# A change to a kernel

A Trainium2 kernel in raw Bass. Each change is traced through the code before it is run; then its result is given, and at the end why.

## The inputs

From the reference program:

~~~python
kernel_name = 'mk_gnn_preln_d2_gnn_r8_443d4d'
~~~

The reference program's inputs, by name, type and shape:

~~~text
x: float32 [6250, 256]
src: int32 [106250]
dst: int32 [106250]
edge_attr_4: float32 [106250, 4]
edge_attr_8: float32 [106250, 8]
node_vec1: float32 [6250, 1]
L0_gnn_sc_w0: float32 [64, 64]
L0_gnn_sc_w1: float32 [64, 64]
L0_gnn_lin1_w0: float32 [64, 64]
L0_gnn_lin1_w1: float32 [64, 64]
L0_gnn_fc_w1: float32 [8, 64]
L0_gnn_fc_w2: float32 [64, 256]
L0_gnn_lin2_w00: float32 [64, 64]
L0_gnn_lin2_w01: float32 [64, 64]
L0_gnn_lin2_w10: float32 [64, 64]
L0_gnn_lin2_w11: float32 [64, 64]
L1_gnn_W1: float32 [256, 256]
L1_gnn_att_src1: float32 [4, 64]
L1_gnn_att_dst1: float32 [4, 64]
L1_gnn_b1: float32 [256]
L1_gnn_W2: float32 [256, 256]
L1_gnn_att_src2: float32 [4, 64]
L1_gnn_att_dst2: float32 [4, 64]
L1_gnn_b2: float32 [256]
~~~

## The kernel

This version passes the check below. Parts that the changes do not touch are left out, as marked.

~~~python
import math
from contextlib import ExitStack
import concourse.bass as bass
from concourse import mybir
F32 = mybir.dt.float32
I32 = mybir.dt.int32
BF16 = mybir.dt.bfloat16
ALU = mybir.AluOpType
ACT = mybir.ActivationFunctionType
AX = mybir.AxisListType
P = 128
NODES, EDGES, FEAT = 6250, 106250, 256
MUL, HEADS, HID = 64, 4, 64
BLOCKS = -(-NODES // P)
TILES = -(-EDGES // P)
PAIRS = -(-TILES // 2)
STEPS = PAIRS + BLOCKS - 1
SLOTS = 2 * STEPS
CHUNKS = -(-TILES // P)
ROWS = CHUNKS * P
SLOT_CHUNKS = -(-SLOTS // P)
SLOT_COLS = SLOT_CHUNKS * P
GROUP = 16
GROUPS = SLOTS // GROUP
HEAD = HID + 1
SUMS = HEADS * HEAD
ROW = SUMS + HEADS
RING = 8
SCORED = 32
SCORED_GROUPS = SLOTS // SCORED
STEPS_IN = SCORED // 2
HALF = SCORED // 2
SELS = 4
# ... lines 34 to 48 left out
def run_all(n, unroll, body):
    for k in range(n):
        body(k, k % unroll)
def run_ahead(eng, n, ahead, body, unroll=2):
    def both(k, u):
        ahead(k + 1, (u + 1) % unroll)
        body(k, u)
# ... lines 56 to 58 left out
def peeled(k, unroll):
    return isinstance(k, int) and k < unroll
def run_stages(eng, n, unroll, bodies):
# ... lines 62 to 66 left out
    lo = -(-(depth + unroll) // unroll) * unroll
# ... lines 68 to 76 left out
    def __init__(self, eng, sem, per=0):
        self.eng, self.sem, self.per, self.base, self.n = eng, sem, per, 0, 0
# ... lines 79 to 84 left out
def build(nc, a, out):
    ctx = ExitStack()
    with ctx:
# ... lines 88 to 90 left out
        def sem(name):
            names[name] = names.get(name, 0) + 1
            held = s.phase.enter_context(nc.semaphore(f"{name}_{names[name]}"))
            s.phase_sems.append(held)
            return held
# ... lines 96 to 101 left out
        def swdge(name, n, counts):
            if name not in s.sent:
                s.sent[name] = [[ctx.enter_context(nc.semaphore(f"{name}{i}")), 0] for i in range(n)]
            before = [(x[0], x[1]) for x in s.sent[name]]
# ... lines 106 to 110 left out
        s.sb, s.sem, s.dram = sb, sem, dram
        s.y_rows = dram("y_rows", (BLOCKS * P, FEAT))
# ... lines 113 to 120 left out
        s.iota = sb("iota", [P, P])
# ... lines 122 to 124 left out
        s.dst_x = sb("dst_x", [P, SLOT_COLS])
        s.last_x = sb("last_x", [P, SLOT_COLS])
        s.blk = sb("blk", [1, SLOT_COLS], I32)
# ... lines 128 to 132 left out
        s.idx = sb("idx", [P, 2, SCORED], I32)
# ... lines 134 to 137 left out
        s.sums = s.z[:, BLOCKS * FEAT:BLOCKS * (FEAT + ROW)]
        s.arena = sb("arena", [P, 2 * SCORED * ROW])
        s.big_ring = s.arena[:, :].rearrange("p (r f) -> p r f", f=ROW)
        s.work = s.arena[:, 0:4096]
        s.ring = s.arena[:, 4096:4096 + RING * FEAT].rearrange("p (r f) -> p r f", f=FEAT)
        s.wk = s.arena[:, 6144:8192]
        s.e8 = s.arena[:, 8192:8192 + 2 * P].rearrange("p (u e) -> p u e", u=2)
        s.h2 = s.arena[:, 8448:8448 + 4 * P].rearrange("p (q a e) -> p q a e", q=2, a=2)
        s.eq = s.arena[:, 8960:8960 + 4 * P].rearrange("p (b k n) -> p b k n", b=2, k=2)
        s.edge_x = s.arena[:, 9472:9472 + 4 * SLOT_COLS].rearrange("p (c s) -> p c s", c=4)
        s.i8 = sb("i8", [P, 2], I32)
        s.w8 = sb("w8", [P, 8 * P])
        s.w2 = sb("w2", [P, FEAT])
        s.ps = ctx.enter_context(nc.psum_tensor("ps", [P, 8, 512], F32))
# ... lines 152 to 171 left out
def setup(nc, s, a):
# ... lines 173 to 183 left out
    def part(n, dt=F32, shape=None):
# ... lines 185 to 199 left out
    last = part(SLOT_COLS, F32, by_e)
# ... lines 201 to 223 left out
    with nc.Block() as block:
        @block.sync
        def _(sp):
            with nc.allow_non_contiguous_dma(reason="896 words, once"):
                sp.dma_start(last_i.unsqueeze(2), a["dst_rows"].rearrange("(c p) e -> p c e", p=P)[:, :, P - 1:P]).then_inc(last_in, 16)
# ... lines 229 to 233 left out
            sp.dma_start(s.blk[:, :], s.block_line.rearrange("n o -> o n")).then_inc(got_blk, 16)
# ... lines 235 to 237 left out
            sp.dma_start(s.keep_line[0:SLOT_COLS, :].rearrange("(c p) o -> c (p o)", p=P), rows2[0:SLOT_CHUNKS, 0:P]).then_inc(line_st, 16)
            sp.dma_start(s.keep_line[SLOT_COLS:SLOT_COLS + P, :].rearrange("n o -> o n"), d1[0:1, 0, :]).then_inc(line_st, 16)
            sp.wait_ge(line_st, 32)
            sp.dma_start(nextk[0:SLOT_CHUNKS, :], s.keep_line[1:SLOT_COLS + 1, :].rearrange("(c p) o -> c (p o)", p=P)).then_inc(got_next, 16)
# ... lines 242 to 246 left out
            for n in range(6):
                sp.dma_start(lines[n], base6[0:SLOT_CHUNKS, n, :].rearrange("c (g s) -> c g s", s=SCORED)).then_inc(put, 16)
# ... lines 249 to 252 left out
        def _(pool):
            step = Chain(pool, pl)
            pool.iota(io_f, [[1, P]], base=0, channel_multiplier=0).then_inc(iotas, 1)
            pool.iota(io_p, [[1, 1]], base=0, channel_multiplier=1).then_inc(iotas, 1)
            pool.iota(j_i, [[64, SLOT_CHUNKS]], base=0, channel_multiplier=0).then_inc(iotas, 1)
            pool.iota(jg_i, [[8, GROUPS]], base=0, channel_multiplier=0).then_inc(iotas, 1)
# ... lines 259 to 262 left out
            for dst, src, got in ((sd, a["sd_rows"], g_sd), (prev, a["prev_rows"], g_sd), (e4, a["ea4_rows"], g_e4)):
                for c in range(SLOT_CHUNKS):
                    pool.indirect_dma_start(out=dst[:, c, :], out_offset=None, in_=src,
                                            in_offset=bass.IndirectOffsetOnAxis(ap=t_slot[:, c:c + 1], axis=0)).then_inc(got, 16)
        @block.vector
        def _(dve):
# ... lines 269 to 282 left out
            half, odd, p16, p8odd, p_and7 = (pf[:, n:n + 1] for n in range(5))
            v.tensor_copy(oddb, odd.broadcast_to([P, P])).then_inc(oddb_ok, 1)
# ... lines 285 to 333 left out
            v.tensor_scalar(flat(npost), flat(npost), -1.0, BIG, ALU.add, ALU.mult).then_inc(seg_ok, 1)
# ... lines 335 to 351 left out
            v.memset(by_s(D)[:, :, SCORED - 1:SCORED], -BIG).then_inc(rep_ok, 1)
            dve.wait_ge(next_t, 1)
            v.tensor_scalar(last[:, :, P - 1], s.ps[:, 3, 2 * P:2 * P + SLOT_CHUNKS], -1.0, 1.0, ALU.mult, ALU.add).then_inc(last_ok, 1)
# ... lines 355 to 383 left out
        def _(act):
            for c in range(SLOT_CHUNKS):
# ... lines 386 to 388 left out
                nc.scalar.activation(s.edge_x[:, :, c * P:(c + 1) * P],
                                     s.ps[:, 4 + c % 2, :].rearrange("p (q e) -> p q e", e=P), ACT.Copy).then_inc(ev, 1)
# ... lines 391 to 393 left out
def norm_stats(nc, s, x=None):
    dv, var_ok, sd_ok, x_ok = (s.sem(n) for n in ("dve_step", "var_ok", "sd_ok", "x_ok"))
    var = s.stat[:, :, 1]
    six = s.wk[:, 0:BLOCKS * 6].rearrange("p (k q) -> p k q", q=6)
    with nc.Block() as block:
        if x is not None:
            @block.sync
            def _(sp):
                sp.dma_start(s.xr, x.rearrange("(k p) f -> p k f", p=P)).then_inc(x_ok, 16)
        @block.vector
        def _(dve):
            step = Chain(dve, dv)
            if x is not None:
                dve.wait_ge(x_ok, 16)
# ... lines 408 to 416 left out
            nc.vector.scalar_tensor_tensor(s.nmr[:, :], s.stat[:, :, 0], -1.0, s.rstd[:, :], ALU.mult, ALU.mult)
# ... lines 418 to 421 left out
def normed(nc, s, dst, k, split):
    kw = dict(bias=s.nmr[:, bass.ds(k, 1)], scale=s.rstd[:, bass.ds(k, 1)])
    row = s.xr[:, bass.ds(k, 1), :].rearrange("p o f -> p (o f)")
    if not split:
        return nc.scalar.activation(dst, row, ACT.Relu, **kw)
    nc.scalar.activation(dst[:, 0:MUL], row[:, 0:MUL], ACT.Relu, **kw)
    return nc.scalar.activation(dst[:, MUL:].rearrange("p (c u) -> p u c", c=3),
                                row[:, MUL:].rearrange("p (u c) -> p u c", c=3), ACT.Relu, **kw)
def project(nc, s, src_of, src_ready, src_used, widths, t_ok, t_sb, mm_ok, mm_used, hT):
    def pe_tile(pe):
        def transpose(k, u):
            pe.wait_ge(src_ready, k + 1)
            if not peeled(k, 2):
# ... lines 435 to 438 left out
        def multiply(k, u):
            pe.wait_ge(t_sb, k + 1)
            if not peeled(k, 2):
                pe.wait_ge(mm_used, k - 1)
            for out, parts in widths(u):
                for n, (half, w) in enumerate(parts):
                    last = nc.tensor.matmul(out, hT[:, u, half, :], w, start=(n == 0), stop=(n == len(parts) - 1))
            last.then_inc(mm_ok, 1)
        return transpose, multiply
    def copy_t(dve, k, u):
        dve.wait_ge(t_ok, k + 1)
        if not peeled(k, 2):
            dve.wait_ge(mm_ok, k - 1)
        nc.vector.tensor_copy(hT[:, u, :, :].rearrange("p h n -> p (h n)"), s.ps[:, u, 0:FEAT]).then_inc(t_sb, 1)
    return pe_tile, copy_t
def conv_nodes(nc, s, a):
    wt, wz, hc_ok, t_ok, t_sb, mm_ok, mm_used, y_ok = (s.sem(n) for n in
        ("weights", "weights_zero", "hc_ok", "t_ok", "t_sb", "mm_ok", "mm_used", "y_ok"))
    stored = [s.sem("y_stored") for _ in range(2)]
    dv, sc_ok = s.sem("dve_step"), s.sem("scales")
    wk = s.work
# ... lines 460 to 463 left out
    res_stored = s.sem("res_stored")
    w = s.wk[:, 0:512].rearrange("p (h f) -> p h f", h=2)
    lo, hi = slice(0, MUL), slice(MUL, P)
# ... lines 467 to 469 left out
    with nc.Block() as block:
        @block.sync
        def _(sp):
            sp.wait_ge(wz, 1)
            for h in range(2):
                for n, (rows, name) in enumerate(((lo, "lin1_w1" if h else "lin1_w0"), (hi, "lin1_w1"),
                                                  (lo, "sc_w1" if h else "sc_w0"), (hi, "sc_w1"))):
                    sp.dma_start(w[rows, h, n * MUL:(n + 1) * MUL], a[name]).then_inc(wt, 16)
            def tile(k, u):
                sp.wait_ge(y_ok, k + 1)
                sp.dma_start(s.y_rows[bass.ds(k * P, P), :], ysb[:, u, :]).then_inc(stored[u], 16)
                sp.wait_ge(mm_used, k + 1)
                sp.dma_start(s.res_rows[bass.ds(k * P, P), :], s.xr[:, bass.ds(k, 1), :].rearrange("p o f -> p (o f)")).then_inc(res_stored, 16)
            run_tiles(sp, BLOCKS, 2, tile)
            sp.wait_ge(res_stored, 16 * BLOCKS)
            for u in range(2):
                sp.wait_ge(stored[u], 16 * ((BLOCKS + 1 - u) // 2))
        @block.scalar
        def _(act):
            def tile(k, u):
                if not peeled(k, 2):
                    act.wait_ge(t_ok, k - 1)
                normed(nc, s, hc[:, u, :], k, True).then_inc(hc_ok, 1)
            run_tiles(act, BLOCKS, 2, tile)
        @block.tensor
        def _(pe):
            pe.wait_ge(wt, 16 * 8)
            run_ahead(pe, BLOCKS, *pe_tile(pe))
        @block.vector
        def _(dve):
            step = Chain(dve, dv)
            nc.vector.memset(s.wk[:, 0:512], 0.0).then_inc(wz, 1)
            step(nc.vector.tensor_scalar(ain, s.acol[:, :], IN_SCALE, None, ALU.mult))
            step(nc.vector.tensor_scalar(aself, s.acol[:, :], IN_SCALE * SELF_SCALE, None, ALU.mult))
            def tile(k, u):
                dve.wait_ge(mm_ok, k + 1)
                if not peeled(k, 2):
                    dve.wait_ge(stored[u], (k - u) * 8)
                ps = s.ps[:, 2 + u, :]
                nc.vector.tensor_scalar(ysb[:, u, :].rearrange("p (h f) -> p h f", h=2),
                                        ps.rearrange("p (h g f) -> p h g f", h=2, g=2)[:, :, 0, :],
                                        ain[:, bass.ds(k, 1)], None, ALU.mult).then_inc(y_ok, 1)
                row = s.xr[:, bass.ds(k, 1), :].rearrange("p o f -> p (o f)")
                vec = row[:, MUL:].rearrange("p (u c) -> p c u", c=3)
                sc = aself[:, bass.ds(k, 1)]
                nc.vector.scalar_tensor_tensor(row[:, 0:MUL], ps[:, 128:192], sc, row[:, 0:MUL], ALU.mult, ALU.add)
                nc.vector.scalar_tensor_tensor(vec[:, 0, :], ps[:, 192:256], sc, vec[:, 0, :], ALU.mult, ALU.add)
                nc.vector.scalar_tensor_tensor(vec[:, 1:3, :], ps[:, 384:512].rearrange("p (c u) -> p c u", c=2), sc,
                                               vec[:, 1:3, :], ALU.mult, ALU.add).then_inc(mm_used, 1)
            run_ahead(dve, BLOCKS, lambda k, u: copy_t(dve, k, u), tile)
def pool_wait(pool, s, sem, value):
# ... lines 521 to 556 stand in the diff
            sp.wait_ge(wz, 2)
            for n in range(GROUP):
                sp.dma_start(w8[8 * n:8 * n + 8, n // 2, n % 2 * 64:n % 2 * 64 + 64], a["fc_w1"]).then_inc(wt, 16)
            for h in range(2):
# ... lines 561 to 663 stand in the diff
            v.memset(s.w8[:, :], 0.0).then_inc(wz, 1)
# ... lines 665 to 724 stand in the diff
    loaded = [s.sem("res_loaded") for _ in range(2)]
    res = s.work[:, 0:512].rearrange("p (u f) -> p u f", u=2)
    zT = s.work[:, 512:1536].rearrange("p (u q n) -> p u q n", u=2, q=4)
    aout = s.work[:, 1536:1536 + BLOCKS]
    zb = s.work[:, 2048:3072].rearrange("p (u f) -> p u f", u=2)
    zc, kept = s.sem("z_copied"), s.sem("kept")
    w = s.wk[:, 0:1024].rearrange("p (q f) -> p q f", q=4)
    parts = [("lin2_w00", 0), ("lin2_w11", 1), ("lin2_w11", 2), ("lin2_w11", 3),
             ("lin2_w10", 1), ("lin2_w10", 2), ("lin2_w10", 3), ("lin2_w01", 0)]
    with nc.Block() as block:
        @block.sync
        def _(sp):
            sp.wait_ge(wz, 1)
            for n, (name, o) in enumerate(parts):
                sp.dma_start(w[n % 2 * 64:n % 2 * 64 + 64, n // 2, o * MUL:(o + 1) * MUL], a[name]).then_inc(wt, 16)
            def tile(k, u):
                if not peeled(k, 2):
                    sp.wait_ge(x_ok, k - 1)
                sp.dma_start(res[:, u, :], s.res_rows[bass.ds(k * P, P), :]).then_inc(loaded[u], 16)
                if not peeled(k, 2):
                    keep(k - 2)
            def keep(k):
                sp.dma_start(s.res_rows[bass.ds(k * P, P), :], s.xr[:, bass.ds(k, 1), :].rearrange("p o f -> p (o f)")).then_inc(kept, 16)
            run_tiles(sp, BLOCKS, 2, tile)
            for k in range(BLOCKS - 2, BLOCKS):
                sp.wait_ge(x_ok, k + 1)
                keep(k)
            sp.wait_ge(kept, 16 * BLOCKS)
        @block.tensor
        def _(pe):
            pe.wait_ge(w_ok, 1)
            def transpose(k, u):
                pe.wait_ge(zc, k + 1)
                if not peeled(k, 2):
                    pe.wait_ge(t_sb, k - 1)
                for q in range(4):
                    last = nc.tensor.transpose(s.ps[:, u, q * P:(q + 1) * P], zb[:, u, q * P:(q + 1) * P], s.ident[:, :])
                last.then_inc(t_ok, 1)
            def multiply(k, u):
                pe.wait_ge(t_sb, k + 1)
                if not peeled(k, 2):
                    pe.wait_ge(x_ok, k - 1)
                for q in range(4):
                    last = nc.tensor.matmul(s.ps[:, 2 + u, 0:FEAT], zT[:, u, q, :], w[:, q, :], start=(q == 0), stop=(q == 3))
# ... lines 769 to 771 left out
        def _(act):
            def tile(k, u):
                if not peeled(k, 2):
                    act.wait_ge(t_ok, k - 1)
                nc.scalar.activation(zb[:, u, :], s.z[:, bass.ds(k * 512, 512)], ACT.Copy).then_inc(zc, 1)
            run_tiles(act, BLOCKS, 2, tile)
        @block.vector
        def _(dve):
            v = nc.vector
            step = Chain(dve, dv)
            v.memset(s.wk[:, 0:1024], 0.0).then_inc(wz, 1)
            step(v.tensor_scalar(aout, s.acol[:, :], AGG_SCALE, None, ALU.mult))
            dve.wait_ge(wt, 16 * 8)
            v.tensor_scalar(w[64:128, 3, 0:MUL], w[64:128, 3, 0:MUL], 1.0 / math.sqrt(3.0), None, ALU.mult).then_inc(w_ok, 1)
            def copy_t(k, u):
                dve.wait_ge(t_ok, k + 1)
                if not peeled(k, 2):
                    dve.wait_ge(mm_ok, k - 1)
                v.tensor_copy(zT[:, u, :, :].rearrange("p q n -> p (q n)"), s.ps[:, u, :]).then_inc(t_sb, 1)
            def tile(k, u):
# ... lines 792 to 795 left out
                ps = s.ps[:, 2 + u, 0:FEAT]
                dve.wait_ge(zc, k + 1)
                v.scalar_tensor_tensor(row[:, 0:MUL], ps[:, 0:MUL], sc, res[:, u, 0:MUL], ALU.mult, ALU.add)
                v.scalar_tensor_tensor(row[:, MUL:].rearrange("p (u c) -> p c u", c=3), ps[:, MUL:].rearrange("p (c u) -> p c u", c=3), sc,
                                       res[:, u, MUL:].rearrange("p (u c) -> p c u", c=3), ALU.mult, ALU.add).then_inc(x_ok, 1)
            run_ahead(dve, BLOCKS, copy_t, tile)
def gat_nodes(nc, s, a):
    names = "wt prep_t prep_sb prep_mm prep_ok in_ok t_ok t_sb mm_ok mm_used dve_step one_ok att_z"
    q = {n: s.sem(n) for n in names.split()}
    stored = [s.sem("h_stored") for _ in range(2)]
    wk = s.work
    hc = wk[:, 0:512].rearrange("p (u f) -> p u f", u=2)
    hT = wk[:, 512:1024].rearrange("p (u h n) -> p u h n", u=2, h=2)
    hrow = wk[:, 1024:1024 + 2 * ROW].rearrange("p (u f) -> p u f", u=2)
# ... lines 810 to 813 left out
    with nc.Block() as block:
# ... lines 815 to 824 left out
        def _(act):
            def tile(k, u):
                if not peeled(k, 2):
# ... lines 828 to 836 left out
        def _(dve):
# ... lines 838 to 841 left out
            def evacuate(k, u):
                dve.wait_ge(q["mm_ok"], k + 1)
                if not peeled(k, 2):
                    dve.wait_ge(stored[u], (k - u) * 8)
                ps = s.ps[:, 2 + u, :]
                v.tensor_copy(hrow[:, u, 0:SUMS].rearrange("p (h f) -> p h f", h=HEADS)[:, :, 0:HID],
                              ps[:, 0:FEAT].rearrange("p (h f) -> p h f", h=HEADS))
                v.tensor_copy(hrow[:, u, SUMS:ROW], ps[:, FEAT:FEAT + HEADS])
                v.tensor_copy(s.asd[:, bass.ds(k, 1), :].rearrange("p o h -> p (o h)"), ps[:, FEAT:FEAT + 8]).then_inc(q["mm_used"], 1)
            run_ahead(dve, BLOCKS, lambda k, u: copy_t(dve, k, u), evacuate)
class attention_weights:
# ... lines 853 to 858 left out
    def load(self, sp):
        q, a, nc = self.q, self.a, self.nc
        sp.dma_start(self.all[:, :, 0:FEAT], a["W" + self.name].rearrange("(h p) f -> p h f", p=P)).then_inc(q["wt"], 16)
        sp.wait_ge(q["att_z"], 1)
        with nc.allow_non_contiguous_dma(reason="512 words, once"):
            for n, kind in enumerate(("src", "dst")):
                for h in range(HEADS):
                    sp.dma_start(self.att[h % 2 * 64:h % 2 * 64 + 64, h // 2, n * 4 + h:n * 4 + h + 1],
                                 a[f"att_{kind}{self.name}"][h:h + 1, :].rearrange("o c -> c o")).then_inc(q["wt"], 16)
    def multiply(self, pe):
        q, s, nc = self.q, self.s, self.nc
        pe.wait_ge(q["wt"], 16 * 9)
# ... lines 871 to 880 left out
    def place(self, dve):
# ... lines 882 to 886 left out
        v.tensor_copy(self.all[:, :, FEAT:FEAT + 8], s.ps[:, 5, 0:16].rearrange("p (h f) -> p h f", h=2)).then_inc(q["prep_ok"], 1)
def gat_edges(nc, s, h_rows):
    idx_ok, parts_ok, hot_ok, look_ok, own_ok, asc_ok, tr_ok, scan_ok, max_ok, maxT_ok = (s.sem(n) for n in
        ("idx_ok", "parts_ok", "hot_ok", "look_ok", "own_ok", "asc_ok", "tr_ok", "scan_ok", "max_ok", "maxT_ok"))
    diff_ok, ex_ok, tail_ok, fall_ok, f_ok, f1_ok, scale_ok, factor_ok, zero_ok = (s.sem(n) for n in
        ("diff_ok", "ex_ok", "tail_ok", "fall_ok", "f_ok", "f1_ok", "scale_ok", "factor_ok", "zero_ok"))
    abs_ok, sel_ok, msg_ok, agg_ok, z_ok, dv, up_ok = (s.sem(n) for n in
        ("abs_ok", "sel_ok", "msg_ok", "agg_ok", "z_ok", "dve_step", "up_ok"))
    seg_in, lin_in, lo_in = ([s.sem(n) for _ in range(2)] for n in ("seg_in", "lin_in", "lo_in"))
    turns = [(SCORED_GROUPS + 1 - u) // 2 for u in range(2)]
    got = s.swdge("got_h", 2, [t * SCORED * 16 for t in turns])
    ring = s.big_ring
    o = [0]
    def part(n, dt=F32):
# ... lines 901 to 903 left out
    sel = part(SELS * 2 * P).rearrange("p (b k n) -> p b k n", b=SELS, k=2)
# ... lines 905 to 927 left out
    ps = s.ps
    bank = [0, 1, 6, 7]
# ... lines 930 to 934 left out
    with nc.Block() as block:
        @block.gpsimd
        def _(pool):
            def gather(g, u):
                pool_wait(pool, s, idx_ok, g + 1)
                for n in range(SCORED):
                    if n % 2 == 0 and not peeled(g, 2):
                        pool_wait(pool, s, agg_ok, (g - 2) * STEPS_IN + n // 2 + 1)
                    pool.indirect_dma_start(out=ring[:, u * SCORED + n, :], out_offset=None, in_=h_rows,
                                            in_offset=bass.IndirectOffsetOnAxis(ap=s.idx[:, u, n:n + 1], axis=0)).then_inc(got[u][0], 16)
            run_all(SCORED_GROUPS, 2, gather)
        @block.sync
        def _(sp):
            lo_lines = s.lo_rows.rearrange("(t k) e -> t (k e)", k=HALF)
            def load(g, u):
                for i in range(2):
                    if not (isinstance(g, int) and g == 0):
                        sp.wait_ge(hot_ok, (g - 1) * 2 + i + 1)
                    sp.dma_start(lo_bc[:, i, :], lo_lines[bass.ds(g * 2 + i, 1), :].broadcast_to([P, HALF * P])).then_inc(lo_in[i], 16)
                if not peeled(g, 2):
                    sp.wait_ge(max_ok, g - 1)
                for h in range(HEADS):
                    sp.dma_start(seg[h * SCORED:(h + 1) * SCORED, u, :, :].rearrange("p t e -> p (t e)"),
                                 s.seg_rows[bass.ds(g * SCORED, SCORED), :]).then_inc(seg_in[u], 16)
                if not peeled(g, 2):
                    sp.wait_ge(f1_ok, g - 1)
                sp.dma_start(lin[:, u, :, :].rearrange("p t n -> p (t n)"), s.line_rows[bass.ds(g, 1), :].broadcast_to([P, 6 * SCORED])).then_inc(lin_in[u], 16)
            run_all(SCORED_GROUPS, 2, load)
        @block.scalar
        def _(act):
            def stage(g, u):
                nc.scalar.activation(s.idx[:, u, :], s.src_x[:, bass.ds(g * SCORED, SCORED)], ACT.Copy).then_inc(idx_ok, 1)
            def own(g, u):
                act.wait_ge(look_ok, (g + 1) * STEPS_IN)
                nc.scalar.activation(x3[:, 2, :], ps[:, 2, 0:P], ACT.Copy)
                nc.scalar.activation(ad, ps[:, 2, P:2 * P], ACT.Copy).then_inc(own_ok, 1)
            def source(g, u, more):
                act.wait_ge(got[u][0], ((g - u) * 8 + 16) * SCORED + got[u][1])
                if not (isinstance(g, int) and g == 0):
                    act.wait_ge(fall_ok, g)
                nc.scalar.activation(heads(x3[:, 1, :]), ring[:, u * SCORED:(u + 1) * SCORED, SUMS:ROW].rearrange("p s h -> p h s"), ACT.Copy).then_inc(asc_ok, 1)
                if more:
                    stage(g + 2, u)
            def exps(g, u):
                act.wait_ge(diff_ok, g + 1)
                if not peeled(g, 2):
                    act.wait_ge(msg_ok, (g - 1) * STEPS_IN)
# ... lines 982 to 985 left out
            def distance(g, q):
                pair = g * STEPS_IN + q
                if not (isinstance(g, int) and g == 0 and q < 2):
                    act.wait_ge(sel_ok, pair - 1)
# ... lines 990 to 992 left out
            def select(g, q):
                pair = g * STEPS_IN + q
                act.wait_ge(abs_ok, pair + 1)
                if not (isinstance(g, int) and g == 0 and q < SELS):
                    act.wait_ge(agg_ok, pair - SELS + 1)
                nc.scalar.activation(sel[:, q % SELS, :, :].rearrange("p k n -> p (k n)"),
                                     away[:, q % 2, :, :].rearrange("p k n -> p (k n)"), ACT.Relu, scale=-1.0, bias=1.0).then_inc(sel_ok, 1)
            def ahead(g, q, n):
                return (g, q + n) if q + n < STEPS_IN else (g + 1, q + n - STEPS_IN)
            def group(g, u, final=False, more=True):
                for q in range(STEPS_IN):
                    if not (final and q + 4 >= STEPS_IN):
                        distance(*ahead(g, q, 4))
                    if not (final and q + 3 >= STEPS_IN):
                        select(*ahead(g, q, 3))
                    if not final:
                        if q == 7:
                            source(g + 1, 1 - u, more)
                        if q == 10:
                            own(g + 1, 1 - u)
                        if q == 13:
                            exps(g + 1, 1 - u)
                            falls(g + 1, 1 - u)
# ... lines 1016 to 1030 left out
        def _(pe):
            t = nc.tensor
            pe.wait_ge(parts_ok, 1)
            def look_up(g, u, q):
                pair = g * STEPS_IN + q
# ... lines 1036 to 1058 left out
            def scale(g):
# ... lines 1060 to 1062 left out
            def collect(g, u, q):
                pair = g * STEPS_IN + q
                pe.wait_ge(msg_ok, pair + 1)
                pe.wait_ge(sel_ok, pair + 1)
                if not (isinstance(g, int) and g == 0 and q < 4):
                    pe.wait_ge(z_ok, g * ADDS + 1 + q - 3 if q >= 4 else (g - 1) * ADDS + 1 + q - 3 + STEPS_IN)
                for k in range(2):
                    last = t.matmul(ps[:, bank[q % 4], 0:ROW], sel[:, q % SELS, k, :], ring[:, u * SCORED + 2 * q + k, :], start=(k == 0), stop=(k == 1))
                last.then_inc(agg_ok, 1)
            def group(g, u, final=False):
                scale(g)
                for q in range(STEPS_IN):
                    if not final and q == 8:
                        source(g + 1)
                    if not final and q == 11:
                        maxima(g + 1)
                    collect(g, u, q)
                    if not final:
                        if 0 <= q - 1 < STEPS_IN // 2:
                            look_up(g + 1, 1 - u, 2 * (q - 1))
                            look_up(g + 1, 1 - u, 2 * (q - 1) + 1)
# ... lines 1084 to 1090 left out
        def _(dve):
# ... lines 1092 to 1106 left out
            def carry(g, u):
                A, B, C, D, E = (lin[:, u, n, :] for n in range(5))
                first, back = ends[:, 0, :], ends[:, 1, :]
# ... lines 1110 to 1147 left out
            def rescale(g):
# ... lines 1149 to 1154 left out
                dst = s.sums[:, bass.ds(block * ROW, SUMS)].rearrange("p (h f) -> p h f", h=HEADS)
                v.tensor_tensor(dst, dst, factor.unsqueeze(2).broadcast_to([P, HEADS, HEAD]), ALU.mult).then_inc(z_ok, 1)
            def message(g, u, q):
# ... lines 1158 to 1161 left out
                rows = ring[:, r:r + 2, 0:SUMS].rearrange("p k (h f) -> p k h f", h=HEADS)
                e = heads(ex[:, u, :])[:, :, 2 * q:2 * q + 2].rearrange("p h k -> p k h").unsqueeze(3).broadcast_to([P, 2, HEADS, HEAD])
                v.tensor_tensor(rows, rows, e, ALU.mult).then_inc(msg_ok, 1)
            def add(g, q):
                pair = g * STEPS_IN + q
                block = dve.value_load(s.blk[0:1, bass.ds(pair * 2, 1)], min_val=0, max_val=BLOCKS - 1)
                dve.wait_ge(agg_ok, pair + 1)
                dve.wait_ge(z_ok, g * ADDS + 1 + q)
                dst = s.sums[:, bass.ds(block * ROW, ROW)]
                v.tensor_tensor(dst, ps[:, bank[q % 4], 0:ROW], dst, ALU.add).then_inc(z_ok, 1)
            def group(g, u, final=False):
                for q in range(STEPS_IN):
                    if q + 2 < STEPS_IN:
                        message(g, u, q + 2)
                    elif not final:
                        message(g + 1, 1 - u, q + 2 - STEPS_IN)
                    if q == 0:
                        if not (isinstance(g, int) and g == 0):
                            add(g - 1, STEPS_IN - 1)
                        rescale(g)
                    else:
                        add(g, q - 1)
                    if not final:
                        n = {0: 0, 2: 1}.get(q)
                        if n is not None:
                            one_hot(g + 1, n)
                        for piece in {9: (scans, carry, maxima), 12: (edges,), 14: (fallen,)}.get(q, ()):
                            piece(g + 1, 1 - u)
# ... lines 1190 to 1209 left out
def own_shares(nc, s, exp_ok, sums_ok, room):
    own, share, rec = (room[:, n * BLOCKS * HEADS:(n + 1) * BLOCKS * HEADS].rearrange("p (k h) -> p k h", h=HEADS) for n in range(3))
    sums = s.sums.rearrange("p (k f) -> p k f", f=ROW)
# ... lines 1213 to 1223 left out
def gat_between(nc, s, a):
# ... lines 1225 to 1229 left out
    def part(n, room="arena"):
# ... lines 1231 to 1239 left out
    ps = s.ps
# ... lines 1241 to 1244 left out
    with nc.Block() as block:
# ... lines 1246 to 1315 left out
        def _(dve):
# ... lines 1317 to 1321 left out
            def divide(k, u):
                if not peeled(k, B):
                    dve.wait_ge(q["in_ok"], k - B + 1)
                sums = s.sums[:, bass.ds(k * ROW, SUMS)]
# ... lines 1326 to 1329 left out
                v.tensor_tensor(x[:, u, :], x[:, u, :], t[:, u, :], ALU.add).then_inc(q["x_ok"], 1)
# ... lines 1331 to 1341 left out
def gat_out(nc, s, a, out):
# ... lines 1343 to 1359 left out
    with nc.Block() as block:
# ... lines 1361 to 1404 left out
        def _(dve):
            v = nc.vector
            own_dve(dve)
            def divide(k, u):
                if not peeled(k, B):
                    dve.wait_ge(q["elu_ok"], k - B + 1)
                sums = s.sums[:, bass.ds(k * ROW, SUMS)]
# ... lines 1412 to 1415 left out
                v.tensor_tensor(x[:, u, :], x[:, u, :], t[:, u, :], ALU.add).then_inc(q["x_ok"], 1)
# ... lines 1417 to 1421 left out
            def add(k, u):
                dve.wait_ge(q["elu_ok"], k + 1)
                dve.wait_ge(res_in[u], (k - u) * (16 // B) + 16)
                v.tensor_tensor(row[:, u, :], row[:, u, :], res[:, u, :], ALU.add).then_inc(q["out_ok"], 1)
            run_stages(dve, BLOCKS, B, [divide, join, lambda k, u: None, elu, add])
def kernel(**inputs):
# ... lines 1428 to 1432 left out
    def rows(x, count, fill):
# ... lines 1434 to 1438 left out
    dst = rows(get("dst"), ROWS * P, none)
# ... lines 1440 to 1464 left out
~~~

## The check

Each version is built for the chip and then run in the instruction-level simulator with its race detector on. The run must end, and the outputs must be finite and agree with the reference within bounds. A version can fail by a data race, a semaphore race, a deadlock, NaN or inf, wrong values, a read of memory that it has not written, or a refusal by the build. The simulator fills memory that was never written with NaN and refuses most reads of bytes that still belong to an earlier tile.

## Change 1, to the kernel above

~~~diff
--- before.py
+++ after.py
@@ -521,36 +521,30 @@
     pool.wait_ge(sem, value)
     if not isinstance(value, int):
         pool.sem_inc(s.passed)
-def gather_slots(pool, s, table, width, idx_ok, got, msg_ok, extra=None):
-    def half(g, u):
-        pool_wait(pool, s, idx_ok, g + 1)
-        if extra:
-            extra(g, u)
-        for n in range(GROUP):
-            r = n % RING
-            if n % 2 == 0 and not (isinstance(g, int) and g == 0 and n < RING):
-                pool_wait(pool, s, msg_ok, g * 8 + n // 2 - RING // 2 + 1)
-            pool.indirect_dma_start(out=s.ring[:, r, 0:width], out_offset=None, in_=table,
-                                    in_offset=bass.IndirectOffsetOnAxis(ap=s.idx[:, u, n:n + 1], axis=0)).then_inc(got[r][0], 16)
-    run_all(GROUPS, 2, half)
-def landed(eng, got, g, n):
-    arrived, before = got[n % RING]
-    eng.wait_ge(arrived, (g * (GROUP // RING) + n // RING + 1) * 16 + before)
 def conv_edges(nc, s, a):
     wt, wz, idx_ok, pre_ok, h_ok, w_ok, msg_ok, sel_ok, agg_ok, zero_ok, z_ok = (s.sem(n) for n in
         ("weights", "weights_zero", "idx_ok", "pre_ok", "h_ok", "w_ok", "msg_ok", "sel_ok", "agg_ok", "zero_ok", "z_ok"))
-    eq_ok = s.sem("eq_ok")
+    x_ok, v_ok = s.sem("x_ok"), s.sem("v_ok")
     got = s.swdge("ring", RING, [SLOTS // RING * 16] * RING)
     got8 = s.swdge("got8_", 2, [0, 0])
-    yg = s.ring[:, :, 0:FEAT]
-    e8, h2 = s.e8, s.h2
+    PAIRED = SLOTS // 2
+    QUADS = PAIRED // 2
+    msg = s.arena[:, 0:4096].rearrange("p (b k f) -> p b k f", b=4, k=2)
+    xs = s.arena[:, 4096:7936].rearrange("p (b k f) -> p b k f", b=3, k=2)
+    sel = s.arena[:, 7936:8960].rearrange("p (b k n) -> p b k n", b=4, k=2)
+    h2 = s.arena[:, 8960:9472].rearrange("p (q a e) -> p q a e", q=2, a=2)
+    tail = s.arena[:, 9472 + 4 * SLOT_COLS:2 * SCORED * ROW]
+    ring = tail[:, 0:RING * FEAT].rearrange("p (r f) -> p r f", f=FEAT)
+    e8 = tail[:, RING * FEAT:RING * FEAT + 2 * P].rearrange("p (u e) -> p u e", u=2)
+    vt = tail[:, RING * FEAT + 2 * P:RING * FEAT + 4 * P].rearrange("p (k f) -> p k f", k=2)[:, :, 0:MUL]
     i8 = s.i8[:, :].unsqueeze(2)
-    msg = s.work[:, 0:2048].rearrange("p (b k f) -> p b k f", b=2, k=2)
-    sel = s.work[:, 2048:4096].rearrange("p (b k c n) -> p b k c n", b=2, k=2, c=4)
-    eq = s.eq
     w8 = s.w8[:, :].rearrange("p (q m) -> p q m", q=8)
     ps = s.ps
-    tail = (GROUPS - 1) % 2
+    pre = lambda quad: ps[:, 0, quad % 2 * 256:quad % 2 * 256 + 256]
+    collected = lambda pair: ps[:, (1, 6, 7)[pair % 3], :]
+    def layer2(pair):
+        col = pair // 2 % 2 * 256
+        return ps[:, 2 + pair % 2 * 2:4 + pair % 2 * 2, col:col + 256]
     with nc.Block() as block:
         @block.sync
         def _(sp):
@@ -561,103 +555,101 @@
                 sp.dma_start(s.w2[h * 64:(h + 1) * 64, 0:FEAT], a["fc_w2"]).then_inc(wt, 16)
         @block.gpsimd
         def _(pool):
-            def scalars(g, u):
-                if not peeled(g, 2):
-                    pool_wait(pool, s, pre_ok, (g - 1) * 4)
+            for g in range(GROUPS):
+                u = g % 2
+                pool.wait_ge(idx_ok, g + 1)
+                if g >= 2:
+                    pool.wait_ge(pre_ok, (g - 1) * 4)
                 pool.indirect_dma_start(out=e8[:, u, :], out_offset=None, in_=a["ea8_rows"],
                                         in_offset=bass.IndirectOffsetOnAxis(ap=i8[:, u, :], axis=0)).then_inc(got8[u][0], 16)
-            gather_slots(pool, s, s.y_rows, FEAT, idx_ok, got, msg_ok, scalars)
+                for n in range(GROUP):
+                    slot = g * GROUP + n
+                    r = slot % RING
+                    if n % 2 == 0 and slot >= RING:
+                        pool.wait_ge(x_ok, (slot - RING) // 2 + 1)
+                    pool.indirect_dma_start(out=ring[:, r, :], out_offset=None, in_=s.y_rows,
+                                            in_offset=bass.IndirectOffsetOnAxis(ap=s.idx[:, u, n:n + 1], axis=0)).then_inc(got[r][0], 16)
         @block.scalar
         def _(act):
-            def stage(g, u):
-                if not peeled(g, 2):
-                    act.wait_ge(msg_ok, (g - 1) * 8)
+            def stage(g):
+                u = g % 2
+                if g >= 2:
+                    act.wait_ge(got[RING - 1][0], ((g - 1) * GROUP // RING) * 16 + got[RING - 1][1])
+                    act.wait_ge(got8[u][0], (g - 2 - u) * 8 + 16 + got8[u][1])
                 nc.scalar.activation(i8[:, u, :], s.idx8[:, bass.ds(g, 1)], ACT.Copy)
                 nc.scalar.activation(s.idx[:, u, 0:GROUP], s.src_x[:, bass.ds(g * GROUP, GROUP)], ACT.Copy).then_inc(idx_ok, 1)
-            def silu(g, q):
-                n = g * 4 + q
-                act.wait_ge(pre_ok, n + 1)
-                if not (isinstance(g, int) and g == 0 and q < 2):
-                    act.wait_ge(w_ok, 2 * (n - 1))
-                nc.scalar.activation(h2[:, q % 2, :, :].rearrange("p a e -> p (a e)"), ps[:, q % 2, 0:2 * P], ACT.Silu,
+            def silu(quad):
+                act.wait_ge(pre_ok, quad + 1)
+                if quad >= 2:
+                    act.wait_ge(w_ok, 2 * (quad - 1))
+                nc.scalar.activation(h2[:, quad % 2, :, :].rearrange("p a e -> p (a e)"), pre(quad), ACT.Silu,
                                      scale=1.0 / math.sqrt(8.0)).then_inc(h_ok, 1)
-            def weights(g, q, b):
-                pair = g * 8 + 2 * q + b
-                act.wait_ge(eq_ok, pair + 1)
+            def scaled(pair):
+                if pair >= 3:
+                    act.wait_ge(msg_ok, pair - 2)
                 for k in range(2):
-                    slot = bass.ds(pair * 2 + k, 1)
-                    for c in range(4):
-                        last = nc.scalar.activation(sel[:, b, k, c, :], eq[:, b, k, :], ACT.Copy, scale=s.edge_x[:, c, slot])
-                last.then_inc(sel_ok, 1)
-            def group(g, u, final=False):
-                for q in range(4):
-                    if q < 3:
-                        silu(g, q + 1)
-                    elif not final:
-                        silu(g + 1, 0)
-                    for b in range(2):
-                        weights(g, q, b)
-                    if q == 1 and not final:
-                        stage(g + 1, 1 - u)
-            stage(0, 0)
-            silu(0, 0)
-            run_all(GROUPS - 1, 2, group)
-            group(GROUPS - 1, tail, True)
+                    slot = 2 * pair + k
+                    arrived, before = got[slot % RING]
+                    act.wait_ge(arrived, (slot // RING + 1) * 16 + before)
+                    x, o = ring[:, slot % RING, :], xs[:, pair % 3, k, :]
+                    for c in range(1, 4):
+                        nc.scalar.activation(o[:, 192 + 64 * c:640].rearrange("p (t f) -> p t f", f=MUL)[:, 0:4:3, :],
+                                             x.rearrange("p (t f) -> p t f", f=MUL)[:, 0:c + 1:c, :], ACT.Copy, scale=s.edge_x[:, c, slot:slot + 1])
+                    last = nc.scalar.activation(o[:, 0:256], x, ACT.Copy, scale=s.edge_x[:, 0, slot:slot + 1])
+                last.then_inc(x_ok, 1)
+            stage(0)
+            stage(1)
+            silu(0)
+            silu(1)
+            for pair in range(PAIRED):
+                quad = (pair - 3) // 2 + 2
+                if pair >= 3 and pair % 2 and quad < QUADS:
+                    silu(quad)
+                if pair % 8 == 6 and 1 <= pair // 8 < GROUPS - 1:
+                    stage(pair // 8 + 1)
+                scaled(pair)
         @block.tensor
         def _(pe):
             pe.wait_ge(wt, 16 * (GROUP + 2))
-            def first(g, u, q):
+            def first(quad):
+                g, q = quad // 4, quad % 4
+                u = g % 2
                 if q == 0:
-                    pe.wait_ge(got8[u][0], (g - u) * 8 + 16)
-                if not (isinstance(g, int) and g == 0 and q < 2):
-                    pe.wait_ge(h_ok, g * 4 + q - 1)
+                    pe.wait_ge(got8[u][0], (g - u) * 8 + 16 + got8[u][1])
+                if quad >= 2:
+                    pe.wait_ge(h_ok, quad - 1)
                 for b in range(2):
-                    last = nc.tensor.matmul(ps[:, q % 2, b * P:(b + 1) * P], w8[:, 2 * q + b, :], e8[:, u, :], start=True, stop=True)
+                    last = nc.tensor.matmul(pre(quad)[:, b * P:(b + 1) * P], w8[:, 2 * q + b, :], e8[:, u, :], start=True, stop=True)
                 last.then_inc(pre_ok, 1)
-            def second(g, q, b):
-                pair = g * 8 + 2 * q + b
-                pe.wait_ge(h_ok, g * 4 + q + 1)
-                if not (isinstance(g, int) and g == 0 and q == 0):
-                    pe.wait_ge(msg_ok, pair - 1)
+            def second(pair):
+                quad = pair // 2
+                pe.wait_ge(h_ok, quad + 1)
+                if pair >= 4:
+                    pe.wait_ge(msg_ok, pair - 3)
                 for k in range(2):
                     rows = slice(64 * k, 64 * k + 64)
-                    last = nc.tensor.matmul(ps[:, 2 + 2 * b + k, 0:FEAT], h2[rows, q % 2, b, :], s.w2[rows, 0:FEAT], start=True, stop=True)
+                    last = nc.tensor.matmul(layer2(pair)[:, k, :], h2[rows, quad % 2, pair % 2, :], s.w2[rows, 0:FEAT], start=True, stop=True)
                 last.then_inc(w_ok, 1)
-            def collect(g, q, b):
-                pair = g * 8 + 2 * q + b
+            def collect(pair):
                 pe.wait_ge(msg_ok, pair + 1)
                 pe.wait_ge(sel_ok, pair + 1)
-                if not (isinstance(g, int) and g == 0 and q == 0):
-                    pe.wait_ge(z_ok, pair - 1)
-                o = ps[:, 6 + b, :]
+                if pair >= 3:
+                    pe.wait_ge(z_ok, pair - 2)
                 for k in range(2):
-                    m = msg[:, b, k, :]
-                    o4, m4 = (x[:, 256:512].rearrange("p (q f) -> p q f", q=4) for x in (o, m))
-                    nc.tensor.matmul(o[:, 0:256], sel[:, b, k, 0, :], m[:, 0:256], start=(k == 0), stop=False, skip_group_check=True)
-                    for c in range(3):
-                        last = nc.tensor.matmul(o4[:, c:4:3 - c, :], sel[:, b, k, 1 + c, :], m4[:, 0:c + 2:c + 1, :],
-                                                start=False, stop=(k == 1 and c == 2), skip_group_check=True)
+                    last = nc.tensor.matmul(collected(pair), sel[:, pair % 4, k, :], msg[:, pair % 4, k, :], start=(k == 0), stop=(k == 1))
                 last.then_inc(agg_ok, 1)
-            def group(g, u, final=False):
-                for q in range(4):
-                    if q < 3:
-                        first(g, u, q + 1)
-                    elif not final:
-                        first(g + 1, 1 - u, 0)
-                    for b in range(2):
-                        second(g, q, b)
-                        if isinstance(g, int) and g == 0 and q == 0 and b == 0:
-                            continue
-                        if b:
-                            collect(g, q, 0)
-                        elif q:
-                            collect(g, q - 1, 1)
-                        else:
-                            collect(g - 1, 3, 1)
-            first(0, 0, 0)
-            run_all(GROUPS - 1, 2, group)
-            group(GROUPS - 1, tail, True)
-            collect(GROUPS - 1, 3, 1)
+            for quad in range(3):
+                first(quad)
+                if quad < 2:
+                    second(2 * quad)
+                    if quad < 1:
+                        second(1)
+            for pair in range(PAIRED):
+                if pair % 2 == 0 and pair // 2 + 3 < QUADS:
+                    first(pair // 2 + 3)
+                if pair + 3 < PAIRED:
+                    second(pair + 3)
+                collect(pair)
         @block.vector
         def _(dve):
             v = nc.vector
@@ -665,60 +657,47 @@
             v.memset(s.w2[:, :], 0.0).then_inc(wz, 1)
             v.memset(s.z[:, 0:BLOCKS * 512], 0.0).then_inc(zero_ok, 1)
             dve.wait_ge(zero_ok, 1)
-            def select(g, q, b):
-                pair = g * 8 + 2 * q + b
-                if not (isinstance(g, int) and g == 0 and q == 0):
-                    dve.wait_ge(agg_ok, pair - 1)
-                for k in range(2):
-                    last = v.tensor_scalar(eq[:, b, k, :], s.iota[:, :], s.dst_x[:, bass.ds(pair * 2 + k, 1)], None, ALU.is_equal)
-                last.then_inc(eq_ok, 1)
-            def messages(g, q, b):
-                pair = g * 8 + 2 * q + b
-                n = 4 * q + 2 * b
+            iota2 = s.iota[:, :].unsqueeze(1).broadcast_to([P, 2, P])
+            def select(pair):
+                if pair >= 4:
+                    dve.wait_ge(agg_ok, pair - 3)
+                v.tensor_tensor(sel[:, pair % 4, :, :], iota2, s.dst_x[:, 2 * pair:2 * pair + 2].unsqueeze(2).broadcast_to([P, 2, P]),
+                                ALU.is_equal).then_inc(sel_ok, 1)
+            def messages(pair):
+                dve.wait_ge(x_ok, pair + 1)
+                x, w, m = xs[:, pair % 3, :, :], layer2(pair), msg[:, pair % 4, :, :]
+                v.tensor_tensor(vt, x[:, :, 448:512], x[:, :, 512:576], ALU.add).then_inc(v_ok, 1)
                 dve.wait_ge(w_ok, pair + 1)
-                landed(dve, got, g, n)
-                landed(dve, got, g, n + 1)
-                w = ps[:, 2 + 2 * b:4 + 2 * b, 0:FEAT].rearrange("p k (q f) -> p k q f", q=4)
-                x = yg[:, n % RING:n % RING + 2, :]
-                m = msg[:, b, :, :]
-                x0 = x[:, :, 0:MUL].unsqueeze(2).broadcast_to([P, 2, 2, MUL])
-                v.tensor_tensor(m.rearrange("p k (h f) -> p k h f", h=2)[:, :, :, 0:MUL], w[:, :, 0:3:2, :], x0, ALU.mult)
-                x1 = x[:, :, MUL:FEAT].rearrange("p k (c f) -> p k c f", c=3)
-                for lo, part in ((64, 3), (320, 1)):
-                    last = v.tensor_tensor(m[:, :, lo:lo + 192].rearrange("p k (c f) -> p k c f", c=3),
-                                           w[:, :, part, :].unsqueeze(2).broadcast_to([P, 2, 3, MUL]), x1, ALU.mult)
-                last.then_inc(msg_ok, 1)
-            add = adder(nc, s, dve, s.z, agg_ok, z_ok, 512, lambda b: ps[:, 6 + b, :])
-            def group(g, u, final=False):
-                for q in range(4):
-                    for b in range(2):
-                        messages(g, q, b)
-                        if not b:
-                            select(g, q, 1)
-                        elif q < 3:
-                            select(g, q + 1, 0)
-                        elif not final:
-                            select(g + 1, 0, 0)
-                        if b:
-                            add(g, q, 0)
-                        elif q:
-                            add(g, q - 1, 1)
-                        elif not (isinstance(g, int) and g == 0):
-                            add(g - 1, 3, 1)
-            select(0, 0, 0)
-            run_all(GROUPS - 1, 2, group)
-            group(GROUPS - 1, tail, True)
-            add(GROUPS - 1, 3, 1)
-def adder(nc, s, dve, sums, agg_ok, z_ok, width, bank):
-    def add(g, q, b):
-        pair = g * 8 + 2 * q + b
-        block = dve.value_load(s.blk[0:1, bass.ds(pair * 2, 1)], min_val=0, max_val=BLOCKS - 1)
-        dve.wait_ge(agg_ok, pair + 1)
-        if not (isinstance(g, int) and g == 0 and q == 0 and b == 0):
-            dve.wait_ge(z_ok, pair)
-        dst = sums[:, bass.ds(block * width, width)]
-        nc.vector.tensor_tensor(dst, bank(b), dst, ALU.add).then_inc(z_ok, 1)
-    return add
+                if pair >= 4:
+                    dve.wait_ge(agg_ok, pair - 3)
+                three = lambda t: t.rearrange("p k (c f) -> p k c f", c=3)
+                thrice = lambda lo: w[:, :, lo:lo + 64].unsqueeze(2).broadcast_to([P, 2, 3, MUL])
+                v.tensor_tensor(three(m[:, :, 64:256]), thrice(192), three(x[:, :, 64:256]), ALU.mult)
+                dve.wait_ge(v_ok, 2 * pair + 1)
+                v.tensor_tensor(x[:, :, 448:512], vt, x[:, :, 576:640], ALU.add).then_inc(v_ok, 1)
+                v.tensor_tensor(three(m[:, :, 256:448]), thrice(128), three(x[:, :, 256:448]), ALU.mult)
+                dve.wait_ge(v_ok, 2 * pair + 2)
+                both = lambda t: t.rearrange("p k (c f) -> p k c f", f=MUL)[:, :, 0:8:7, :]
+                v.tensor_tensor(both(m), w[:, :, 0:128].rearrange("p k (c f) -> p k c f", c=2), both(x[:, :, 0:512]), ALU.mult).then_inc(msg_ok, 1)
+            def add(pair):
+                block = dve.value_load(s.blk[0:1, bass.ds(pair * 2, 1)], min_val=0, max_val=BLOCKS - 1)
+                dve.wait_ge(agg_ok, pair + 1)
+                if pair:
+                    dve.wait_ge(z_ok, pair)
+                dst = s.z[:, bass.ds(block * 512, 512)]
+                v.tensor_tensor(dst, collected(pair), dst, ALU.add).then_inc(z_ok, 1)
+            for pair in range(3):
+                select(pair)
+            for pair in range(2):
+                messages(pair)
+            for pair in range(PAIRED):
+                if pair + 2 < PAIRED:
+                    messages(pair + 2)
+                if pair + 3 < PAIRED:
+                    select(pair + 3)
+                if pair:
+                    add(pair - 1)
+            add(PAIRED - 1)
 def conv_out(nc, s, a):
     wt, wz, ld_ok, t_ok, t_sb, mm_ok, x_ok, dv, w_ok = (s.sem(n) for n in
         ("weights", "weights_zero", "res_loaded", "t_ok", "t_sb", "mm_ok", "x_ok", "dve_step", "w_ok"))
~~~

### Trace

1. The diff in order.
- `gather_slots` and `landed` are removed; their waits move inline.
- Semaphores: `eq_ok` goes, `x_ok` and `v_ok` come.
- Arena views: `msg` (4 buffers), `xs` (3), `sel` (4), `h2`, `ring`, `e8`, `vt`.
- PSUM: `pre` in bank 0, `collected` in 1/6/7, `layer2` in 2 to 5, each of `pre` and `layer2` with a column half.
- Pool: an unrolled gather freed by `x_ok`.
- ACT: `stage`, `silu`, and `scaled`, which writes `xs`.
- PE: `first`, `second`, and `collect` with two matmuls per pair.
- DVE: one-instruction `select`, new `messages`, `add` inline, `adder` removed.

2. Sizes. BLOCKS = 49, TILES = 831, PAIRS = 416, STEPS = 464, SLOTS = 928, GROUPS = 58, PAIRED = 464, QUADS = 232, SLOT_COLS = 1024. The arena has 2*32*264 = 16896 columns. `msg` takes 0:4096, `xs` 4096:7936 (3*2*640), `sel` 7936:8960, `h2` 8960:9472, `edge_x` 9472:13568, and `tail` has 3328 columns, of which ring 2048, `e8` 256 and `vt` 256 are used. No overlap, and `edge_x` keeps its place.

3. Do the new products equal the old? Old output tiles: 0 is s0·w0·x0, 1 to 3 are s0·w3·x_c, 4 to 6 are s_c·w2·x0, and 7 is the sum over c of s_c·w1·x_c. In `scaled`, `o[:, 192 + 64 * c:640]` taken `[0:4:3]` gives tiles 3+c and 6+c; input `[0:c + 1:c]` gives tiles 0 and c. So tiles 4 to 6 hold s_c·x0 and 7 to 9 hold s_c·x_c. `vt` adds 7 and 8, then tile 7 becomes `vt` plus 9. Weights are `thrice(192)` = w3, `thrice(128)` = w2, and `both` pairs w0 with tile 0 and w1 with tile 7. The algebra agrees.

4. Is the same-engine chain on DVE ordered? `v_ok` gets two increments per pair. The second add waits for 2*pair+1, and the last multiply for 2*pair+2. The next pair overwrites `vt` only after that wait. The Trainium skill's Vector engine page says the DRAIN alone does not make a read after write safe; these waits supply it.

5. SBUF reuse. `xs[pair % 3]`: ACT waits `msg_ok` >= pair-2, so messages(pair-3) ended. `msg` and `sel` modulo 4: `agg_ok` >= pair-3, so collect(pair-4) ended. `h2`: silu(quad) waits `w_ok` >= 2*(quad-1), covering both pairs of quad-2. Ring: slot 8 waits `x_ok` >= 1, slot 926 waits for 460, covering pair 459 that read slots 918 and 919. All hold.

6. Does `stage` overwrite indices still in use, since it waits only ring slot 7? stage(2) comes at pair 14, after ACT itself waited in scaled(0..13) for slots 0 to 27. All 16 gathers of group 0 are therefore known landed. `got8` for g=2 waits 16, and g=3 also 16. The last, stage(57) at pair 454, follows slots through 907, past group 55's last slot 895. Covered. Each `got` semaphore has only one DMA in flight, because slot+8 waits for `x_ok`.

7. Deadlock? PE meets first(8) at pair 10 and needs group 2's `e8`, hence stage(2) at ACT pair 14. ACT must finish scaled(13), needing `msg_ok` 11. messages(10) needs `w_ok` 11, from second(10) at PE pair 7, and `agg_ok` 7. DVE's earlier waits want collects no later than 7, while PE has done 0 to 9. silu(7) needs first(7), issued at PE pair 8, and `w_ok` 12, from second(11) there. The circle does not close. Start: second(4) needs silu(2) at ACT pair 3, whose `w_ok` is 2. End: the last silu, quad 231, is at pair 461; first(231) is at pair 456. The counts end properly.

8. Are the PSUM contents kept? `start=True` clears bits of the whole bank, but each `first` and `second` output is a single closed matmul, so no partial sum is lost. `collected` accumulates in a bank of its own, and `z_ok` >= pair-2 means add(pair-3) has read it. Operands are legal: 512 columns in one bank, and one PSUM input per DVE instruction.

9. Can two engines be in one bank together? The old `ps[:, q % 2, ...]` and `ps[:, 2 + 2 * b + k, 0:FEAT]` used half of each bank and waited for the reader of that bank. The new `pre` keeps both quads in bank 0. first(3) writes columns 256:512 and waits only `h_ok` >= 2; silu(2) reads columns 0:256 of bank 0 and waits `pre_ok` >= 3. Neither waits for the other.

10. The same for `layer2`. second(4) writes banks 2 and 3 at columns 0:256 (4//2%2 = 0), and waits `msg_ok` >= 1. messages(2) reads banks 2 and 3 at columns 256:512 and needs `w_ok` >= 3. Its completion is `msg_ok` 3, which second(4) does not ask for; its start does not need second(4) either. Middle trip: second(203) writes banks 4 and 5 with `msg_ok` >= 200, while messages(201), in the same banks, ends at 202. Last trip: second(463) waits 460, while messages(461) ends at 462. Is there an indirect edge? collect(pair-4) precedes second(pair) in PE order and, of the messages, needs only messages(pair-4); silu's `w_ok` waits concern PE. None orders messages(pair-2) against second(pair).

11. The bytes are disjoint, so no value is overwritten. The Trainium skill's PSUM page, however, says a TensorE write with a VectorE or ScalarE access to one bank and quadrant collides even at disjoint columns, and must be guarded by bank. All 128 partitions are used, so every quadrant meets.

12. Weighing. Values, SBUF reuse, counts and liveness close. What remains is missing bank-level ordering between PE and DVE in banks 2 to 5, and PE and ACT in bank 0, recurring through the loop. The check counts a bank conflict as a data race. A detector working on bytes alone, or on actual overlap of a lucky schedule, would let it through, which keeps doubt. The forecast is a PSUM bank conflict.

Verdict before the run: it fails with a data race (chance of passing: 42 in 100).

### Result

The version failed with a data race.

~~~text
PsumBankConflict: PSUM bank conflict (core 0): Activation READ(ps) and the earlier PE WRITE(ps) both use PSUM bank 0, partitions 0-31, and nothing orders them: the earlier instruction is PE instruction #270 and engine Activation is only synchronized with PE instructions through #268.
Prior Instruction I-10559 :  PE Matmult out=[dt.float32@ps_set+384:[[4096, 128], [1, 128]]] in=[dt.float32@arena_set+15616:[[16896, 128], [1, 128]], dt.float32@w8_set+896:[[1024, 128], [1, 128]]] start_tensor_calc=True stop_tensor_calc=True tile_size=(128, 128) tile_position=(0, 0)  update:S[pre_ok_1]++1
Current Instruction I-4554 : ACT Activation wait:S[w_ok_1]>=2 out=[dt.float32@arena_set+8960:[[16896, 128], [1, 256]]] in=[dt.float32@ps_set:[[4096, 128], [1, 256]], 0, 0.35355339059327373, 0] func=ActivationFunctionType.Silu  update:S[h_ok_1]++1
~~~

## Trying a fix

Step 9 found this. Offset 384 with `w8` offset 896 is `first(3)`; `w_ok` >= 2 with output 8960 is `silu(2)`, known only through PE #268, not #270. Each writer must await its bank's last reader; step 10's `layer2` needs this too.

~~~diff
--- before.py
+++ after.py
@@ -617,6 +617,6 @@
                 if q == 0:
                     pe.wait_ge(got8[u][0], (g - u) * 8 + 16 + got8[u][1])
-                if quad >= 2:
-                    pe.wait_ge(h_ok, quad - 1)
+                if quad:
+                    pe.wait_ge(h_ok, quad)
                 for b in range(2):
                     last = nc.tensor.matmul(pre(quad)[:, b * P:(b + 1) * P], w8[:, 2 * q + b, :], e8[:, u, :], start=True, stop=True)
@@ -625,6 +625,6 @@
                 quad = pair // 2
                 pe.wait_ge(h_ok, quad + 1)
-                if pair >= 4:
-                    pe.wait_ge(msg_ok, pair - 3)
+                if pair >= 2:
+                    pe.wait_ge(msg_ok, pair - 1)
                 for k in range(2):
                     rows = slice(64 * k, 64 * k + 64)
~~~

`first(quad)` now follows `silu(quad - 1)`, and `second(pair)` follows `messages(pair - 2)`, so no reader shares its bank with a writer. The risk is deadlock. At an even PE pair p, `first` needs the silu at ACT pair p+3, hence `msg_ok` p and `w_ok` p+2, both already supplied. `second(p + 3)` needs `messages(p + 1)`, which needs only `agg_ok` p-2. The start closes likewise, so a pass is likely; a hidden fault remains possible. Chance of passing: 84 in 100.

The patched version passed the check.

The pass bears out both waits together; the `layer2` wait had no run alone, and the patched version was not run on a chip. The patch cures the fault but gives up `first(quad)` beside `silu(quad - 1)` and four `layer2` pairs in flight, now two, so the column halves add no depth. "needs only `agg_ok` p-2" is false: `messages(p + 1)` also waits `x_ok` and `w_ok`, both >= p+2.

## Why change 1 failed

The deciding rule, in the message and on the Trainium skill's PSUM page, is that ordering is owed per bank and quadrant; disjoint columns do not help. Before the change, `ps[:, q % 2, 0:2 * P]` gave neighbouring quads separate banks, and `pe.wait_ge(msg_ok, pair - 1)` held each `layer2` bank for its reader.

A chip would be harmed if the two overlap in time: by that page the collision raises an error and readers mostly get wrong data. No chip was run.

The trace in hindsight. Steps 9 and 11 decided it, and both hold. The result settles the doubt in step 12 about "A detector working on bytes alone": the checker goes by bank and by missing order. Step 10's second fault, `second(4)` on `msg_ok` >= 1 against `messages(2)` in banks 2 and 3, follows from the code but no message reports it; the patched version does not have it. No deciding step rested on left-out lines.

To carry over. When a change packs double buffers into column halves of one PSUM bank, check that each TensorE write is ordered, directly or through other waits, against every ScalarE or VectorE access to that bank in the same 32-partition quadrants, not only against the reader of its own columns.
